# A change to a kernel

A Trainium2 kernel in raw Bass. Each change is traced through the code before it is run; then its result is given, and at the end why.

## The inputs

The reference program's inputs, by name, type and shape:

~~~text
x: float32 [64, 32, 256]
ctx_1024: float32 [64, 257, 256]
mask_Bx1xSxS2_bf0: bool [64, 1, 32, 257]
L0_xattn_q_w: float32 [256, 256]
L0_xattn_q_b: float32 [256]
L0_xattn_k_w: float32 [256, 256]
L0_xattn_k_b: float32 [256]
L0_xattn_v_w: float32 [256, 256]
L0_xattn_v_b: float32 [256]
L0_xattn_o_w: float32 [256, 256]
L0_xattn_o_b: float32 [256]
L0_attn_Wq: float32 [256, 256]
L0_attn_bq: float32 [256]
L0_attn_Wk: float32 [256, 256]
L0_attn_bk: float32 [256]
L0_attn_Wv: float32 [256, 256]
L0_attn_bv: float32 [256]
L0_attn_Wo: float32 [256, 256]
L0_attn_bo: float32 [256]
L0_ffn_weight: float8_e4m3fn [256, 256]
L0_ffn_weight_scale: float32 []
L0_ffn_bias: float32 [256]
L1_xattn_w_q: float32 [256, 256]
L1_xattn_b_q: float32 [256]
L1_xattn_w_k: float32 [256, 256]
L1_xattn_b_k: float32 [256]
L1_xattn_w_v: float32 [256, 256]
L1_xattn_b_v: float32 [256]
L1_xattn_w_o: float32 [256, 256]
L1_xattn_b_o: float32 [256]
L1_attn_gate_w1: float32 [256, 64]
L1_attn_gate_b1: float32 [64]
L1_attn_gate_w2: float32 [64, 32]
L1_attn_gate_b2: float32 [32]
L1_attn_U_w: float32 [256, 32]
L1_attn_V_w: float32 [256, 32]
L1_attn_conv_w: float32 [256, 3]
L1_attn_out_w: float32 [32, 256]
L1_attn_out_b: float32 [256]
L1_ffn_router_w: float32 [256, 8]
L1_ffn_router_b: float32 [8]
L1_ffn_sw1: float32 [256, 512]
L1_ffn_sb1: float32 [512]
L1_ffn_sw2: float32 [512, 256]
L1_ffn_sb2: float32 [256]
L1_ffn_rw1: float32 [8, 256, 512]
L1_ffn_rb1: float32 [8, 512]
L1_ffn_rw2: float32 [8, 512, 256]
L1_ffn_rb2: float32 [8, 256]
~~~

## The kernel

This version passes the check below. Parts that the changes do not touch are left out, as marked.

~~~python
from contextlib import ExitStack
import numpy as np
import concourse.bass as bass
from concourse import mybir
F32 = mybir.dt.float32
F32R = mybir.dt.float32r
BF16 = mybir.dt.bfloat16
I32 = mybir.dt.int32
U8 = mybir.dt.uint8
FP8 = mybir.dt.float8e4
ALU = mybir.AluOpType
ACT = mybir.ActivationFunctionType
AX = mybir.AxisListType
B, S, D = 64, 32, 256
SK = 257
SP = SK + SK % 2
P = 128
NT = B * S // P
BT = P // S
H, DH = 16, 16
G = H // BT
L = BT
LAST = 32 + 2 * G
KC = D // P
U = 4
R, GH = 32, 64
E, HID = 8, 512
HM = HID // P
TG = 4
TOP = 2
SLOTS = (TOP * B * S + E * (P - 1)) // P
SB = 4
EPS = 1e-5
MASKED = -1e30
CAUSAL = -1e9
def build(nc, a):
    with ExitStack() as ctx:
        def sb(name, shape, dt=F32):
            return ctx.enter_context(nc.sbuf_tensor(name, shape, dt))
        def sem(name):
            return ctx.enter_context(nc.semaphore(name))
        x1_weights = ctx.enter_context(ExitStack())
        def x1_sb(name, shape, dt=F32):
            return x1_weights.enter_context(nc.sbuf_tensor(name, shape, dt, side="right"))
        class Scratch(ExitStack):
            def __call__(self, name, shape, dt=F32):
                return self.enter_context(nc.sbuf_tensor(name, shape, dt))
        psum = ctx.enter_context(nc.psum_tensor("psum", [P, 8, 512], F32))
# ... lines 49 to 62 left out
        chain = sem("chain")
        chained = [0]
        passed = {}
        def hold(eng, semaphore, count):
            if eng not in passed:
                passed[eng] = sem(f"passed_{len(passed)}")
            eng.wait_ge(semaphore, count)
            eng.sem_inc(passed[eng], 1)
        def link(dve, ins, n=1):
            ins.then_inc(chain, 1)
            chained[0] += 1
            dve.wait_ge(chain, chained[0])
# ... lines 75 to 85 left out
        def act_sqrt(act, n):
            nc.scalar.preload_act_table(ACT.Sqrt)
            act.wait_ge(var_ready, layers.index(n) + 1)
            nc.scalar.activation(ln_tmp[:, 0, :], ln_mv[:, :, 1], ACT.Sqrt, bias=eps[:, 0:1]).then_inc(sqrt_ready, 1)
# ... lines 90 to 100 left out
        def dve_normalise(t, out):
            return nc.vector.tensor_scalar(out, x[:, t, :], ln_mv[:, t, 0:1], ln_rstd[:, bass.ds(t, 1)],
                                           ALU.subtract, ALU.mult)
        class Small:
            def __init__(self, name, cross):
                self.name, self.cross = name, cross
# ... lines 107 to 126 left out
        def bank(u, k):
            return psum[:, 2 * u + k, :]
        def steps(eng, step):
            for s in range(U):
                step(lambda d: (s - d, (s - d) % U), lambda d: s - d >= 0)
            with eng.Fori(1, NT // U) as i:
                for u in range(U):
                    step(lambda d: (U * i + u - d, (u - d) % U), lambda d: True)
            for s in range(NT, NT + U):
                step(lambda d: (s - d, (s - d) % U), lambda d: s - d < NT)
# ... lines 137 to 256 left out
        def take_heads(src, dst):
            for l in range(L):
                q = slice(S * l, S * l + S)
                v = src[q].rearrange("p k (j l d) -> p l (k j) d", l=L, d=DH)[:, l]
                ins = nc.scalar.copy(dst[q], v.rearrange("p (g b) d -> p g b d", g=G))
            return ins
        def spread_heads(copy, src, dst):
            for r in range(2):
                for rb in range(2):
                    v = src[64 * rb:64 * rb + 64, 0:D].rearrange("p (bb j r q) -> p r bb j q", bb=BT // 2, j=L // 2, r=2)[:, r]
                    w = dst[64 * r:64 * r + 64].rearrange("p j (bb rb) q -> p rb bb j q", rb=2)[:, rb]
                    ins = copy(w, v)
            return ins
# ... lines 270 to 334 left out
        def spread_keys(eng, dst, src):
            return eng.tensor_tensor(
                dst.rearrange("p b (l q) -> p b l q", l=L),
                src.rearrange("p (b q) -> p b q", b=BT).unsqueeze(2).broadcast_to([P, BT, L, S]),
                head_scale[:].unsqueeze(1).unsqueeze(3).broadcast_to([P, BT, L, S]), ALU.mult)
# ... lines 340 to 349 left out
        def row_stats(dve, t, updated, count, stats):
            hold(dve, updated, count)
            nc.vector.bn_stats(bn_out[:, t, :], x[:, t, :]).then_inc(stats, 1)
        def pool_bias(pool, norm_ready, x_biased, bias_ready, b_o):
            pool.wait_ge(bias_ready, 1)
            with pool.Fori(0, NT) as t:
                pool.wait_ge(norm_ready, t + 1)
                nc.gpsimd.tensor_tensor(x[:, t, :], x[:, t, :], b_o, ALU.add).then_inc(x_biased, 1)
# ... lines 358 to 380 left out
        ROUNDS = NT // U
# ... lines 382 to 463 left out
            def normalise(i):
                for u in range(U):
                    t = U * i + u
                    nc.scalar.activation(f8_xn[:, i % 2, u, :], x[:, t, :], ACT.Identity, bias=f8_shift[:, t:t + 1],
                                         scale=ln_rstd[:, t:t + 1]).then_inc(f8["norm_ready"], 1)
            def scale(i):
                act.wait_ge(f8["inv_ready"], i + 1)
                for u in range(U):
                    v = f8_xn[:, i % 2, u, :]
                    nc.scalar.activation(v, v, ACT.Identity, scale=f8_inv[:, u:u + 1]).then_inc(f8["scaled"], 1)
# ... lines 474 to 503 left out
        J = BT * G
# ... lines 505 to 539 left out
        def context_high(act, t, par, k):
            act.wait_ge(x1["ctx_loaded"], 16 * (t + 1))
            nc.scalar.activation(x1_cs[par][0][:, k, :], x1_ctx[:, k, :], ACT.Copy).then_inc(x1["ctx_high"], 1)
        def mask(act, t, par):
            act.wait_ge(x1["mask_loaded"], 16 * (t + 1))
            nc.scalar.activation(x1_mask[par][:, 0:SK], x1_mask8[:], ACT.Copy).then_inc(x1["mask_ready"], 1)
        def queries_high(act, t):
            nc.scalar.activation(x1_qhigh[:].rearrange("p h g c -> p g h c"),
                                 x1_qT[:, :, bass.ds(t * P, P)].rearrange("p g (h c) -> p g h c", h=2),
                                 ACT.Copy).then_inc(x1["q_high"], 1)
# ... lines 550 to 570 left out
        ORDER = [(0, "k0", 1, 0), (1, "k1", 1, 0), (2, "plT", 1, -1), (3, "v", 1, 0),
# ... lines 572 to 574 left out
        PIECES = len(ORDER)
        LEAD = 13
        HJ = J // 2
        STACK = 2 * 32 + HJ
        def kv_bank(n):
            return psum[:, n % 2, :]
        def place(kind, b=0):
            return next(n for n, (_, k, bb, _) in enumerate(ORDER) if (k, bb) == (kind, b))
        def kv_count(n, t):
            return PIECES // 2 * (t + 1) + n // 2 - (LEAD // 2 - n % 2)
        def kv_free(eng, n, t):
            eng.wait_ge(x1[f"kv{n % 2}_free"], kv_count(n, t))
        def kv_done(eng, n, t):
            eng.wait_ge(x1[f"kv{n % 2}_done"], kv_count(n, t))
        def kv_taken(eng, n, t):
            eng.wait_ge(x1[f"kv{n % 2}_free"], kv_count(n, t) + 1)
        def x1_tiles(eng, tile):
            tile(0, 0, False, True, True)
            with eng.Fori(0, (NT - 2) // 2) as i:
                for n in range(2):
                    tile(2 * i + (1 + n), (1 + n) % 2, True, True, True)
            tile(NT - 1, (NT - 1) % 2, True, True, False)
            tile(NT, NT % 2, True, False, False)
        def exact(out, pairs, first, last, **kw):
            for n, (v, w) in enumerate(pairs):
                mm = nc.tensor.matmul(out, v, w, start=(first and n == 0), stop=(last and n == len(pairs) - 1), **kw)
            return mm
        def parts(v, w):
            return ((v[0], w[0]), (v[0], w[1]), (v[1], w[0]))
# ... lines 604 to 637 left out
        def x1_no_piece(pe, n, t):
            kv_free(pe, n, t)
            pe.sem_inc(x1[f"kv{n % 2}_done"], 1)
            pe.sem_inc(x1[f"kv{n % 2}_free"], 1)
# ... lines 642 to 651 left out
            def last_key(t, h):
                kv_taken(pe, place("plT", h), t)
                nc.tensor.matmul(psum[:, 6 + h, :], x1_plT[:], x1_vlbd[:, h, :, :].rearrange("p j d -> p (j d)"),
                                 start=False, stop=True, skip_group_check=True).then_inc(x1["last_done"], 1)
# ... lines 656 to 791 left out
            def inverse(h, n):
                c = slice(h * HJ, (h + 1) * HJ)
                nc.vector.tensor_scalar(x1_void[:, c], x1_nmax[:, c], 1e10, 0.0, ALU.mult, ALU.mult)
                nc.vector.reciprocal(x1_rinv[:, c], x1_sum[:, c]).then_inc(x1["rinv_ready"], 1)
                dve.wait_ge(x1["rinv_ready"], 2 * n + 1)
                nc.vector.tensor_tensor(x1_rinv[:, c], x1_rinv[:, c], x1_void[:, c], ALU.add).then_inc(x1["rinv_ready"], 1)
            def heads(h, n):
                dve.wait_ge(x1["rinv_ready"], 2 * n + 2)
                dve.wait_ge(x1["last_done"], n + 1)
                c = slice(h * HJ, (h + 1) * HJ)
                pick_heads(psum[:, 6 + h:7 + h, :], x1_rinv[:, c], x1_o[:, c, :]).then_inc(x1["heads_ready"], 1)
# ... lines 803 to 851 left out
        def x1_context(pool, t, par):
            high, low = x1_cs[par]
            pool.wait_ge(x1["ctx_high"], KC * (t + 1))
            nc.gpsimd.tensor_tensor(low[:], x1_ctx[:], high[:].bitcast(F32), ALU.subtract).then_inc(x1["ctx_split"], 1)
        def x1_pool(pool):
            def queries(t):
                own = x1_qT[:, :, bass.ds(t * P, P)].rearrange("p g (h c) -> p g h c", h=2)
                hold(pool, x1["q_high"], t + 1)
                nc.gpsimd.tensor_tensor(x1_qlow[:].rearrange("p h g c -> p g h c"), own, x1_qhigh[:].rearrange("p h g c -> p g h c").bitcast(F32),
                                        ALU.subtract).then_inc(x1["q_low"], 1)
# ... lines 862 to 905 left out
        mx = {s: sem(f"mix1_{s}") for s in (
            "weights_loaded", "taps_ready", "bias_ready", "norm_ready", "xT_done", "xT_ready", "huv_done", "h_ready",
            "gate_done", "gate_ready", "sum_ready", "gu_ready", "glob_ready", "out_done", "x_biased", "x_updated", "stats_ready")}
        def turned(u):
            return psum[:, 5 + 2 * (u // 2), (u % 2) * D:(u % 2 + 1) * D]
        def mix_vector(dve):
# ... lines 912 to 920 left out
            def normalise(i):
                if i > 0:
                    dve.wait_ge(mx["xT_done"], U * i)
                for u in range(U):
                    dve_normalise(U * i + u, sm_xn[:, u, :]).then_inc(mx["norm_ready"], 1)
            normalise(0)
            for i in range(ROUNDS):
# ... lines 928 to 930 left out
                dve.wait_ge(mx["huv_done"], i + 1)
                dve.wait_ge(mx["h_ready"], i + 1)
                nc.vector.tensor_tensor_scan(mx_sum[on_u, :], mx_keep[on_v, :], psum[on_v, 1, :], 0.0, ALU.mult,
                                             ALU.add).then_inc(mx["sum_ready"], 1)
# ... lines 935 to 946 left out
        def mix_tensor(pe):
            pe.wait_ge(mx["weights_loaded"], 16 * 8)
            def turn(i):
                for u in range(U):
                    pe.wait_ge(mx["norm_ready"], U * i + u + 1)
                    for k in range(KC):
                        mm = nc.tensor.transpose(turned(u)[:, k * P:(k + 1) * P], sm_xn[:, u, k * P:(k + 1) * P], ident[:])
                    mm.then_inc(mx["xT_done"], 1)
            turn(0)
            pe.wait_ge(mx["taps_ready"], 3 * KC + 4)
            for i in range(ROUNDS):
                xT = mx_xT[i % 2]
                pe.wait_ge(mx["xT_ready"], U * (i + 1))
                for k in range(KC):
                    mm = nc.tensor.matmul(psum[:, 1, :], mx_w[:, k, :], xT[:, 1, k, 1:1 + U * P], start=(k == 0), stop=(k == KC - 1))
                mm.then_inc(mx["huv_done"], 1)
                for u in range(U):
                    if i > 0:
                        pe.wait_ge(mx["x_updated"], U * (i - 1) + u + 1)
                    for k in range(KC):
                        for j in range(3):
                            nc.tensor.matmul(bank(u, 0)[:, k * P:(k + 1) * P], xT[:, j, k, u * P + j:(u + 1) * P + j],
                                             mx_taps[:, k, j, :], start=(k == 0 and j == 0), stop=False, skip_group_check=True)
                    if u == 0:
                        pe.wait_ge(mx["h_ready"], i + 1)
                        nc.tensor.matmul(psum[on_u, 3, :], mx_w2[:], mx_h[:], start=True, stop=True).then_inc(mx["gate_done"], 1)
                        if i + 1 < ROUNDS:
                            turn(i + 1)
                pe.wait_ge(mx["glob_ready"], i + 1)
                for u in range(U):
                    nc.tensor.matmul(bank(u, 0)[:, 0:D], mx_glob[on_u, u * P:(u + 1) * P], mx_wo[on_u, :], start=False, stop=True,
                                     skip_group_check=True).then_inc(mx["out_done"], 1)
        def mix_scalar(act):
            act_sqrt(act, "mix1")
            nc.scalar.preload_act_table(ACT.Sigmoid)
            act.wait_ge(mx["taps_ready"], 3 * KC + 4)
            def take(i):
                for u in range(U):
                    act.wait_ge(mx["xT_done"], U * i + (u // 2 + 1) * 2)
                    for j, (s0, s1) in enumerate(((0, S - 1), (0, S), (1, S))):
                        src = turned(u).rearrange("p (k b s) -> p k b s", k=KC, b=BT)
                        dst = mx_xT[i % 2][:, j, :, 1 + u * P:1 + (u + 1) * P].rearrange("p k (b s) -> p k b s", b=BT)
                        ins = nc.scalar.activation(dst[:, :, :, s0:s1], src[:, :, :, s0:s1], ACT.Copy)
                    ins.then_inc(mx["xT_ready"], 1)
            take(0)
            for i in range(ROUNDS):
                act.wait_ge(mx["huv_done"], i + 1)
                nc.scalar.activation(mx_h[:], psum[0:GH, 1, :], ACT.Relu, bias=mx_b1[:, 0:1]).then_inc(mx["h_ready"], 1)
                act.wait_ge(mx["gate_done"], i + 1)
                nc.scalar.activation(mx_gate[on_u, :], psum[on_u, 3, :], ACT.Sigmoid, bias=mx_b2[on_u, 0:1]).then_inc(mx["gate_ready"], 1)
                if i + 1 < ROUNDS:
                    take(i + 1)
        me_ws = sb("me_ws", [P, 2, 1024])
        me_b1 = sb("me_b1", [P, HM])
        me_b2 = sb("me_b2", [P, D])
        me_rw = sb("me_rw", [P, KC, E])
        me_rb = sb("me_rb", [P, E])
        me_before = sb("me_before", [P, E, E])
        me = {s: sem(f"moe1_{s}") for s in (
            "weights_loaded", "experts_loaded", "lT_done", "lT_ready", "logits_done", "logits_read", "exp_ready", "sel_ready", "counted",
            "slots_ready", "expert_ready", "rows_written", "stored", "mixed")}
        used = {"norm_ready": "norm_ready", "xT_done": "qT_done", "xT_ready": "qT_ready", "up_done": "exponent_ready", "h_ready": "magic_ready", "down_done": "out_done", "acc_ready": "x_updated", "x_biased": "x_biased", "s_biased": "scaled", "s_h_ready": "q_ready", "s_up_done": "amax_ready", "hT_done": "added", "hT_ready": "stats_ready"}
        me.update({s: f8[was] for s, was in used.items()})
        later = {"sT_done": "xT_done", "sT_ready": "xT_ready", "y_done": "out_done", "y_ready": "x_updated"}
        me.update({s: mx[was] for s, was in later.items()})
        def ready(eng, name, n):
            eng.wait_ge(me[name], (NT if name in used or name in later else 0) + n)
        row_loaded = [sem(f"moe1_row_loaded{u}") for u in range(SB)]
        y_stored = [sem(f"moe1_y_stored{u}") for u in range(SB)]
        y_gathered = [sem(f"moe1_y_gathered{gr}") for gr in range(NT // TG)]
        me_rows = nc.dram_tensor("moe1_rows", (SLOTS * P, D), F32).ap()
        me_outs = nc.dram_tensor("moe1_outs", (SLOTS * P, D), F32).ap()
        NG = NT // TG
        PAIRS = U // 2
        def turned_tokens(i, v):
            return psum[:, PAIRS * (i % 2) + v, :]
        def logits():
            return psum[:, 7, 0:NT * E].rearrange("p (t e) -> p t e", t=NT)
        def counts(k):
            return psum[:, 6, k * NT * E:(k + 1) * NT * E]
        def moe_prep_vector(dve):
            dve.wait_ge(me["weights_loaded"], 16 * 11)
            dve_rstd(dve, "moe1")
            for t in range(NT):
                dve_normalise(t, me_xn[:, t, :]).then_inc(me["norm_ready"], 1)
        def moe_prep_tensor(pe):
            pe.wait_ge(me["weights_loaded"], 16 * 11)
            def turn(i):
                for v in range(PAIRS):
                    for n in range(2):
                        t = U * i + 2 * v + n
                        ready(pe, "norm_ready", t + 1)
                        for k in range(KC):
                            mm = nc.tensor.transpose(turned_tokens(i, v)[:, (n * KC + k) * P:(n * KC + k + 1) * P],
                                                     me_xn[:, t, k * P:(k + 1) * P], ident[:])
                    mm.then_inc(me["xT_done"], 1)
            turn(0)
            for i in range(NG):
                if i + 1 < NG:
                    turn(i + 1)
                ready(pe, "xT_ready", PAIRS * (i + 1))
                if i >= 2:
                    pe.wait_ge(me["lT_ready"], i - 1)
                for k in range(KC):
                    mm = nc.tensor.matmul(psum[0:E, 4 + i % 2, :], me_rw[:, k, :], me_xT[:, k, i * U * P:(i + 1) * U * P],
                                          start=(k == 0), stop=(k == KC - 1))
                mm.then_inc(me["lT_done"], 1)
            pe.wait_ge(me["lT_ready"], NG)
            for t in range(NT):
                mm = nc.tensor.transpose(psum[:, 7, t * E:(t + 1) * E], me_lT[:, t * P:(t + 1) * P], ident[0:E, 0:E])
            mm.then_inc(me["logits_done"], 1)
        def moe_prep_scalar(act):
            act_sqrt(act, "moe1")
            def turn(i):
                for v in range(PAIRS):
                    n = PAIRS * i + v
                    ready(act, "xT_done", n + 1)
                    nc.scalar.activation(me_xT[:, :, n * 2 * P:(n + 1) * 2 * P].rearrange("p k (u s) -> p k u s", u=2),
                                         turned_tokens(i, v).rearrange("p (u k s) -> p k u s", u=2, k=KC),
                                         ACT.Copy).then_inc(me["xT_ready"], 1)
            turn(0)
            for i in range(NG):
                if i + 1 < NG:
                    turn(i + 1)
                act.wait_ge(me["lT_done"], i + 1)
                nc.scalar.activation(me_lT[:, i * U * P:(i + 1) * U * P], psum[0:E, 4 + i % 2, :], ACT.Copy).then_inc(me["lT_ready"], 1)
            act.wait_ge(me["logits_read"], 1)
            nc.scalar.activation(me_pr[:], me_pr[:], ACT.Exp).then_inc(me["exp_ready"], 1)
        def moe_gates(dve):
            wide = [P, NT, E]
            dve.wait_ge(me["logits_done"], 1)
            link(dve, nc.vector.tensor_tensor(me_pr[:], logits(), me_rb[:].unsqueeze(1).broadcast_to(wide), ALU.add))
            link(dve, nc.vector.tensor_reduce(me_st[:], me_pr[:], AX.X, ALU.max))
            nc.vector.tensor_tensor(me_pr[:], me_pr[:], me_st[:].unsqueeze(2).broadcast_to(wide), ALU.subtract).then_inc(me["logits_read"], 1)
            dve.wait_ge(me["exp_ready"], 1)
            link(dve, nc.vector.tensor_reduce(me_st[:], me_pr[:], AX.X, ALU.add))
            link(dve, nc.vector.reciprocal(me_st[:], me_st[:]))
            link(dve, nc.vector.tensor_tensor(me_pr[:], me_pr[:], me_st[:].unsqueeze(2).broadcast_to(wide), ALU.mult))
            full = [P, NT, E, E]
            mine, other = me_pr[:].unsqueeze(3).broadcast_to(full), me_pr[:].unsqueeze(2).broadcast_to(full)
            link(dve, nc.vector.tensor_tensor(me_cmp, other, mine, ALU.is_equal))
            link(dve, nc.vector.tensor_tensor(me_cmp, me_cmp, me_before[:].unsqueeze(1).broadcast_to(full), ALU.mult))
            link(dve, nc.vector.tensor_tensor(me_cmp2, other, mine, ALU.is_gt))
            link(dve, nc.vector.tensor_tensor(me_cmp, me_cmp, me_cmp2, ALU.add))
            link(dve, nc.vector.tensor_reduce(me_rank[:], me_cmp, AX.X, ALU.add))
            nc.vector.tensor_scalar(me_sel[:].rearrange("p e t -> p t e"), me_rank[:], 2.0, None, ALU.is_lt).then_inc(me["sel_ready"], 1)
            for c in range(TOP):
                link(dve, nc.vector.tensor_scalar(me_pick[:, c], me_rank[:], float(c), None, ALU.is_equal))
        def moe_slots(dve):
            dve.wait_ge(me["counted"], 1)
            wide = [P, E, NT]
            before, count = (counts(k).rearrange("p (e t) -> p e t", e=E) for k in range(2))
            link(dve, nc.vector.tensor_tensor_scan(me_run[:].rearrange("p e t -> p (e t)"), me_keep[:], counts(1), 0.0, ALU.mult, ALU.add))
            link(dve, nc.vector.tensor_scalar(me_whole[:], me_run[:, :, NT - 1], float(P - 1), None, ALU.add))
            link(dve, nc.vector.tensor_scalar(me_whole[:], me_whole[:], B * S * TOP - P, None, ALU.bitwise_and))
            link(dve, nc.vector.tensor_copy(me_size[:], me_whole[:]))
            link(dve, nc.vector.tensor_tensor_scan(me_end[:], me_one[:], me_size[:], 0.0, ALU.mult, ALU.add))
            link(dve, nc.vector.tensor_tensor(me_size[:], me_end[:], me_size[:], ALU.subtract))
            link(dve, nc.vector.tensor_tensor(me_run[:], me_run[:], me_size[:].unsqueeze(2).broadcast_to(wide), ALU.add))
            link(dve, nc.vector.tensor_tensor(me_run[:], me_run[:], count, ALU.subtract))
            link(dve, nc.vector.tensor_tensor(me_run[:], me_run[:], before, ALU.add))
            both = [P, TOP, NT, E]
            link(dve, nc.vector.tensor_tensor(me_prod[:], me_pick[:],
                                              me_run[:].rearrange("p e t -> p t e").unsqueeze(1).broadcast_to(both), ALU.mult))
            link(dve, nc.vector.tensor_reduce(me_slot_f[:], me_prod[:], AX.X, ALU.add))
            nc.vector.tensor_copy(me_slot[:], me_slot_f[:]).then_inc(me["slots_ready"], 1)
            tiles = [1, SLOTS, E]
            link(dve, nc.vector.tensor_tensor(me_past[:], me_end[0:1].unsqueeze(1).broadcast_to(tiles),
                                              me_first[0:1].unsqueeze(2).broadcast_to(tiles), ALU.is_le))
            link(dve, nc.vector.tensor_reduce(me_owner_f[:], me_past[:], AX.X, ALU.add))
            nc.vector.tensor_scalar(me_owner[:], me_owner_f[:], float(E - 1), None, ALU.min).then_inc(me["expert_ready"], 1)
            link(dve, nc.vector.tensor_tensor(me_prod[:], me_pick[:], me_pr[:].unsqueeze(1).broadcast_to(both), ALU.mult))
            link(dve, nc.vector.tensor_reduce(me_gate[:], me_prod[:], AX.X, ALU.add))
        def shared_psum(gr, tau):
            return psum[:, 4 + tau // 2, (tau % 2) * D:(tau % 2) * D + D]
        def shared_tensor(pe, groups):
            def up(gr):
                for m in range(HM):
                    if gr > 0:
                        ready(pe, "h_ready", HM * (gr - 1) + m + 1)
                    for k in range(KC):
                        mm = nc.tensor.matmul(psum[:, m, :], me_ws[:, 0, k * HID + m * P:k * HID + (m + 1) * P],
                                              me_xT[:, k, gr * TG * P:(gr + 1) * TG * P], start=(k == 0), stop=(k == KC - 1))
                    mm.then_inc(me["up_done"], 1)
            def down(gr):
                if gr > 0:
                    ready(pe, "acc_ready", TG * gr)
                for m in range(HM):
                    ready(pe, "h_ready", HM * gr + m + 1)
                    for tau in range(TG):
                        mm = nc.tensor.matmul(shared_psum(gr, tau), me_h[:, gr % 2, m, tau * P:(tau + 1) * P],
                                              me_ws[:, 1, m * D:(m + 1) * D], start=(m == 0 and tau % 2 == 0),
                                              stop=(m == HM - 1), skip_group_check=True)
                mm.then_inc(me["down_done"], 1)
            up(groups[0])
            up(groups[1])
            for gr in groups:
                if gr == 0:
                    count_tokens(pe)
                down(gr)
                if gr + 2 in groups:
                    up(gr + 2)
        def count_tokens(pe):
            pe.wait_ge(me["sel_ready"], 1)
            for k in range(2):
                mm = nc.tensor.matmul(psum[:, 6, k * NT * E:(k + 1) * NT * E], me_count[:, k, :],
                                      me_sel[:].rearrange("p e t -> p (e t)"), start=(k == 0), stop=(k == 1), skip_group_check=True)
            mm.then_inc(me["counted"], 1)
        def shared_scalar(act, groups):
            for gr in groups:
                for m in range(HM):
                    if gr > 1:
                        ready(act, "down_done", gr - 1)
                    ready(act, "up_done", HM * gr + m + 1)
                    nc.scalar.activation(me_h[:, gr % 2, m, :], psum[:, m, :], ACT.Gelu, bias=me_b1[:, m:m + 1]).then_inc(me["h_ready"], 1)
        def shared_vector(dve, groups):
            for gr in groups:
                ready(dve, "down_done", gr + 1)
                ready(dve, "x_biased", TG * (gr + 1))
                for tau in range(TG):
                    t = TG * gr + tau
                    nc.vector.tensor_tensor(x[:, t, :], shared_psum(gr, tau), x[:, t, :], ALU.add).then_inc(me["acc_ready"], 1)
        def expert_of(eng, i):
            return eng.value_load(me_owner[0:1, i:i + 1], min_val=0, max_val=E - 1)
        def slot_tensor(pe):
            pe.wait_ge(me["expert_ready"], 1)
            pe.wait_ge(me["experts_loaded"], 16 * (E + 2))
            ready(pe, "h_ready", HM * NG)
            ready(pe, "acc_ready", NT)
            def turn(i):
                pe.wait_ge(row_loaded[i % SB], 16 * (i // SB + 1))
                if i >= 2:
                    ready(pe, "sT_ready", i - 1)
                for k in range(KC):
                    mm = nc.tensor.transpose(psum[:, 4 + i % 2, k * P:(k + 1) * P], me_row[:, i % SB, k * P:(k + 1) * P], ident[:])
                mm.then_inc(me["sT_done"], 1)
            turn(0)
            e = expert_of(pe, 0)
            for i in range(SLOTS + 1):
                if i > 0:
                    ready(pe, "s_h_ready", i)
                    if i > 2:
                        ready(pe, "hT_ready", i - 2)
                    for m in range(HM):
                        mm = nc.tensor.transpose(psum[:, 2 + (i - 1) % 2, m * P:(m + 1) * P], me_sh[:, (i - 1) % 2, m * P:(m + 1) * P], ident[:])
                    mm.then_inc(me["hT_done"], 1)
                if i < SLOTS:
                    ready(pe, "sT_ready", i + 1)
                    if i >= 2:
                        ready(pe, "s_biased", i - 1)
                    for k in range(KC):
                        w = me_w[:, bass.ds(e, 1), 0, k * HID:(k + 1) * HID].rearrange("p e c -> p (e c)")
                        mm = nc.tensor.matmul(psum[:, i % 2, :], me_sT[:, i % 2, k, :], w, start=(k == 0), stop=(k == KC - 1))
                    mm.then_inc(me["s_up_done"], 1)
                if i > 0:
                    ready(pe, "hT_ready", i)
                    if i > 2:
                        ready(pe, "y_ready", i - 2)
                    for m in range(HM):
                        w = me_w[:, bass.ds(own, 1), 1, m * D:(m + 1) * D].rearrange("p e c -> p (e c)")
                        mm = nc.tensor.matmul(psum[:, 6 + (i - 1) % 2, 0:D], me_hT[:, (i - 1) % 2, m, :], w, start=(m == 0), stop=(m == HM - 1))
                    mm.then_inc(me["y_done"], 1)
                own = e
                if i + 1 < SLOTS:
                    turn(i + 1)
                    e = expert_of(pe, i + 1)
        def slot_scalar(act):
            def turn(i):
                ready(act, "sT_done", i + 1)
                if i >= 2:
                    ready(act, "s_up_done", i - 1)
                nc.scalar.activation(me_sT[:, i % 2].rearrange("p k s -> p (k s)"), psum[:, 4 + i % 2, 0:D], ACT.Copy).then_inc(me["sT_ready"], 1)
            turn(0)
            for i in range(SLOTS):
                if i + 1 < SLOTS:
                    turn(i + 1)
                ready(act, "s_biased", i + 1)
                if i >= 2:
                    ready(act, "hT_done", i - 1)
                nc.scalar.activation(me_sh[:, i % 2, :], me_sb[:, i % 2, :], ACT.Gelu).then_inc(me["s_h_ready"], 1)
        def slot_vector(dve):
            dve.wait_ge(me["expert_ready"], 1)
            dve.wait_ge(me["experts_loaded"], 16 * (E + 2))
            e = expert_of(dve, 0)
            for i in range(SLOTS + 1):
                if i < SLOTS:
                    ready(dve, "s_up_done", i + 1)
                    if i >= 2:
                        ready(dve, "s_h_ready", i - 1)
                    b = me_eb1[:, bass.ds(e, 1), :].rearrange("p e c -> p (e c)")
                    nc.vector.tensor_tensor(me_sb[:, i % 2, :], psum[:, i % 2, :], b, ALU.add).then_inc(me["s_biased"], 1)
                if i > 0:
                    ready(dve, "y_done", i)
                    if i > SB:
                        dve.wait_ge(y_stored[(i - 1) % SB], 16 * ((i - 1) // SB))
                    b = me_eb2[:, bass.ds(own, 1), :].rearrange("p e c -> p (e c)")
                    nc.vector.tensor_tensor(me_y[:, (i - 1) % SB, :], psum[:, 6 + (i - 1) % 2, 0:D], b, ALU.add).then_inc(me["y_ready"], 1)
                own = e
                if i + 1 < SLOTS:
                    e = expert_of(dve, i + 1)
                if i < SLOTS:
                    ready(dve, "hT_done", i + 1)
                    if i >= 2:
                        ready(dve, "y_done", i - 1)
                    nc.vector.tensor_copy(me_hT[:, i % 2].rearrange("p m s -> p (m s)"), psum[:, 2 + i % 2, :]).then_inc(me["hT_ready"], 1)
        def mix_experts(dve, tokens):
            for t in tokens:
                dve.wait_ge(y_gathered[t // TG], 16 * TOP * TG)
                link(dve, nc.vector.scalar_tensor_tensor(out=x[:, t, :], in0=me_got[:, 0, t, :], scalar=me_gate[:, 0, t:t + 1], in1=x[:, t, :],
                                               op0=ALU.mult, op1=ALU.add))
                nc.vector.scalar_tensor_tensor(out=x[:, t, :], in0=me_got[:, 1, t, :], scalar=me_gate[:, 1, t:t + 1], in1=x[:, t, :],
                                               op0=ALU.mult, op1=ALU.add).then_inc(me["mixed"], 1)
        def moe_pool(pool):
            pool.wait_ge(me["weights_loaded"], 16 * 11)
            for t in range(NT):
                ready(pool, "norm_ready", t + 1)
                nc.gpsimd.tensor_tensor(x[:, t, :], x[:, t, :], me_b2[:], ALU.add).then_inc(me["x_biased"], 1)
            pool.wait_ge(me["slots_ready"], 1)
            for t in range(NT):
                for c in range(TOP):
                    nc.gpsimd.indirect_dma_start(me_rows, bass.IndirectOffsetOnAxis(me_slot[:, c, t:t + 1], 0), me_xn[:, t, :],
                                                 None).then_inc(me["rows_written"], 16)
            for u in range(SB):
                pool.wait_ge(y_stored[u], 16 * len(range(u, SLOTS, SB)))
            for t in range(NT):
                for c in range(TOP):
                    nc.gpsimd.indirect_dma_start(me_got[:, c, t, :], None, me_outs,
                                                 bass.IndirectOffsetOnAxis(me_slot[:, c, t:t + 1], 0)).then_inc(y_gathered[t // TG], 16)
        def moe_sync(sp):
            sp.wait_ge(mx["norm_ready"], 1)
            sp.wait_ge(mx["xT_done"], 1)
            sp.wait_ge(mx["xT_ready"], 1)
            sp.wait_ge(mx["x_biased"], 1)
            for dst, src in ((me_keep, "keep"), (me_one, "one"), (me_first, "first"), (me_count, "count")):
                sp.dma_start(dst[:], a[f"moe1_{src}"]).then_inc(me["weights_loaded"], 16)
            for e in range(E):
                sp.dma_start(me_w[:, e], a["moe1_w"][e]).then_inc(me["experts_loaded"], 16)
            for dst, src in ((me_eb1, "eb1"), (me_eb2, "eb2")):
                sp.dma_start(dst[:], a[f"moe1_{src}"]).then_inc(me["experts_loaded"], 16)
            sp.wait_ge(me["rows_written"], 16 * TOP * NT)
            def load(i):
                if i >= SB:
                    ready(sp, "sT_done", i - SB + 1)
                sp.dma_start(me_row[:, i % SB, :], me_rows[i * P:(i + 1) * P, :]).then_inc(row_loaded[i % SB], 16)
            for i in range(SB):
                load(i)
            for i in range(SLOTS):
                if i + SB < SLOTS:
                    load(i + SB)
                ready(sp, "y_ready", i + 1)
                sp.dma_start(me_outs[i * P:(i + 1) * P, :], me_y[:, i % SB, :]).then_inc(y_stored[i % SB], 16)
            for gr in range(NG):
                sp.wait_ge(me["mixed"], TG * (gr + 1))
                sp.dma_start(out_tiles[:, TG * gr:TG * (gr + 1), :], x[:, TG * gr:TG * (gr + 1), :]).then_inc(me["stored"], 16)
            sp.wait_ge(me["stored"], 16 * NG)
        with Scratch() as scratch:
            for c in smalls:
                c.w_qkv = scratch(f"{c.name}_w_qkv", [P, KC, 3 * D])
                c.w_o = scratch(f"{c.name}_w_o", [P, KC, D])
                c.b_qk = scratch(f"{c.name}_b_qk", [P, 2 * D])
                c.b_v = scratch(f"{c.name}_b_v", [P, KC, P])
                c.b_o = scratch(f"{c.name}_b_o", [P, D])
            sm_xT = scratch("sm_xT", [P, U, KC, P])
            sm_cT = scratch("sm_cT", [P, U, KC, P])
            sm_qk = scratch("sm_qk", [P, U, 2, D])
            sm_cosd = scratch("sm_cosd", [P, 2, D])
            sm_sind = scratch("sm_sind", [P, 2, D])
            sm_vbd = scratch("sm_vbd", [P, U, G, BT, 64])
            sm_kbd = scratch("sm_kbd", [P, U, KC, BT, P])
            sm_qT = scratch("sm_qT", [P, U, KC, P])
            sm_p = scratch("sm_p", [P, U, BT * G, S])
            sm_max = scratch("sm_max", [P, U, BT * G])
            sm_sum = scratch("sm_sum", [P, U, BT * G])
            sm_rinv = scratch("sm_rinv", [P, U, BT * G])
            sm_pT = scratch("sm_pT", [P, U, BT * G, S])
            sm_o = scratch("sm_o", [P, U, BT * G, DH])
            sm_oT = scratch("sm_oT", [P, U, KC, BT, S])
            f8_xn = scratch("f8_xn", [P, 2, U, D])
            f8_magic = scratch("f8_magic", [P, U, D])
            f8_q = scratch("f8_q", [P, U, D], BF16)
            f8_qT = scratch("f8_qT", [P, U, KC, P], BF16)
            f8_amax = scratch("f8_amax", [P, U])
            f8_scale = scratch("f8_scale", [P, U])
            f8_inv = scratch("f8_inv", [P, U])
            f8_total = scratch("f8_total", [P, 2, U])
            f8_shift = scratch("f8_shift", [P, NT])
            f8_int = scratch("f8_int", [P, KC * D], I32)
            f8_mag = scratch("f8_mag", [P, KC * D], I32)
            f8_high = scratch("f8_high", [P, KC * D])
            f8_byte = scratch("f8_byte", [P, KC * D], U8)
        with Scratch() as scratch:
            x1_xT = scratch("x1_xT", [P, KC, U * P])
            x1_qT = scratch("x1_qT", [P, G, NT * P])
            x1_mask = [scratch(f"x1_mask{n}", [P, SP], BF16) for n in range(2)]
            x1_wks = [scratch(f"x1_wk{n}", [P, KC, D], F32R) for n in ("h", "l")]
            x1_wvs = [scratch(f"x1_wv{n}", [P, KC, D], F32R) for n in ("h", "l")]
            x1_cs = [[scratch(f"x1_ctx{par}{n}", [P, KC, BT * SP + LAST], F32R) for n in ("h", "l")] for par in range(2)]
            x1_qhigh = scratch("x1_qhigh", [P, 2, G, 2 * S], F32R)
            x1_qlow = scratch("x1_qlow", [P, 2, G, 2 * S], F32R)
            x1_qh = scratch("x1_qh", [P, 2, G, 2, P], F32R)
            x1_ql = scratch("x1_ql", [P, 2, G, 2, P], F32R)
            x1_k = scratch("x1_k", [P, 2, G, SP], F32R)
            x1_v = scratch("x1_v", [P, 2, 2, D])
# ... lines 1350 to 1366 left out
            mx_gu = scratch("mx_gu", [GH + R, U * P])
            mx_glob = scratch("mx_glob", [GH + R, U * P])
        x1_weights.close()
        with Scratch() as scratch:
            me_xT = scratch("me_xT", [P, KC, NT * P])
            me_h = scratch("me_h", [P, 2, HM, TG * P])
            me_xn = scratch("me_xn", [P, NT, D])
            me_w = scratch("me_w", [P, E, 2, 1024])
            me_eb1 = scratch("me_eb1", [P, E, HID])
            me_eb2 = scratch("me_eb2", [P, E, D])
            me_count = scratch("me_count", [P, 2, P])
            me_keep = scratch("me_keep", [P, E * NT])
            me_one = scratch("me_one", [P, E])
            me_first = scratch("me_first", [P, SLOTS])
            me_pr = scratch("me_pr", [P, NT, E])
            me_st = scratch("me_st", [P, NT])
            me_rank = scratch("me_rank", [P, NT, E])
            me_sel = scratch("me_sel", [P, E, NT])
            me_pick = scratch("me_pick", [P, TOP, NT, E])
            me_prod = scratch("me_prod", [P, TOP, NT, E])
            me_run = scratch("me_run", [P, E, NT])
            me_whole = scratch("me_whole", [P, E], I32)
            me_size = scratch("me_size", [P, E])
            me_end = scratch("me_end", [P, E])
            me_slot_f = scratch("me_slot_f", [P, TOP, NT])
            me_slot = scratch("me_slot", [P, TOP, NT], mybir.dt.uint32)
            me_gate = scratch("me_gate", [P, TOP, NT])
            me_past = scratch("me_past", [1, SLOTS, E])
            me_owner_f = scratch("me_owner_f", [1, SLOTS])
            me_owner = scratch("me_owner", [1, SLOTS], I32)
            me_row = scratch("me_row", [P, SB, D])
            me_sT = scratch("me_sT", [P, 2, KC, P])
            me_sb = scratch("me_sb", [P, 2, HID])
            me_sh = scratch("me_sh", [P, 2, HID])
            me_hT = scratch("me_hT", [P, 2, HM, P])
            me_y = scratch("me_y", [P, SB, D])
            me_lT = me_h[0:E, 0].rearrange("e m s -> e (m s)")
            me_cmp, me_cmp2 = (v[:].rearrange("p a (t e f) -> p (a t) e f", e=E, f=E) for v in (me_sb, me_sh))
        with Scratch() as scratch:
            scratch("me_shared", [P, KC * NT * P + 2 * HM * TG * P])
            me_got = scratch("me_got", [P, TOP, NT, D])
        block = ctx.enter_context(nc.Block())
        @block.sync
        def _(sp):
            for i in range(NT // U):
                sp.dma_start(x[:, U * i:U * (i + 1), :], x_tiles[:, U * i:U * (i + 1), :]).then_inc(x_loaded[i], 16)
            for dst, src in ((ident, "ident"), (eps, "eps"), (head_scale, "head_scale"), (rope_cos, "rope_cos"),
                             (rope_sin, "rope_sin"), (causal, "causal"), (hide, "hide"),
                             (row_pick, "row_pick")):
                sp.dma_start(dst[:], a[src]).then_inc(consts_loaded, 16)
            sp.dma_start(f8_bits[:], a["ffn0_w"]).then_inc(f8["weights_loaded"], 16)
            sp.dma_start(f8_ws[:], a["ffn0_ws"]).then_inc(f8["weights_loaded"], 16)
            sp.dma_start(f8_bias[:], a["ffn0_bias"]).then_inc(f8["weights_loaded"], 16)
            for c in smalls:
                for w, dst in (("w_qkv", c.w_qkv), ("w_o", c.w_o), ("b_qk", c.b_qk), ("b_v", c.b_v), ("b_o", c.b_o)):
                    sp.dma_start(dst[:], a[f"{c.name}_{w}"]).then_inc(c.weights_loaded, 16)
                if c.cross:
                    for u in range(U):
                        sp.dma_start(sm_cT[:, u], a["ctx32"][u]).then_inc(c.ctx_loaded[u], 16)
                    with sp.Fori(1, NT // U) as i:
                        for u in range(U):
                            hold(sp, sm["v_done"], U * (i - 1) + u + 1)
                            sp.dma_start(sm_cT[:, u], a["ctx32"][U * i + u]).then_inc(c.ctx_loaded[u], 16)
            for dst, src in ((x1_wq, "wq"), (x1_wk, "wk"), (x1_wv, "wv"), (x1_wo, "wo"), (x1_bq, "bq"), (x1_bk, "bk"),
                             (x1_bv, "bv"), (x1_bo, "bo")):
                sp.dma_start(dst[:], a[f"xattn1_{src}"]).then_inc(x1["weights_loaded"], 16)
            for dst, src in ((mx_w[:], "w"), (mx_b1[:], "b1"), (mx_w2[:], "w2"), (mx_b2[on_u, :], "b2"), (mx_conv[:], "conv"),
                             (mx_wo[on_u, :], "wo"), (mx_bo[:], "bo"), (mx_keep[on_v, :], "keep")):
                sp.dma_start(dst, a[f"mix1_{src}"]).then_inc(mx["weights_loaded"], 16)
            for dst, src in ((me_ws, "ws"), (me_b1, "b1"), (me_b2, "b2"), (me_rw, "rw"), (me_rb, "rb"), (me_before, "before")):
                sp.dma_start(dst[:], a[f"moe1_{src}"]).then_inc(me["weights_loaded"], 16)
            sp.dma_start(me_rows.rearrange("(p n) (k c) -> p (n k) c", p=P, c=P),
                         ident[:].unsqueeze(1).broadcast_to([P, SLOTS * KC, P])).then_inc(me["weights_loaded"], 16)
            sp.dma_start(x1_ctx[:], a["ctx"][0]).then_inc(x1["ctx_loaded"], 16)
            sp.dma_start(x1_mask8[:], a["mask"][0]).then_inc(x1["mask_loaded"], 16)
            with sp.Fori(1, NT) as t:
                hold(sp, x1["ctx_split"], t)
                sp.dma_start(x1_ctx[:], a["ctx"][t]).then_inc(x1["ctx_loaded"], 16)
                hold(sp, x1["mask_ready"], 1 + t)
                sp.dma_start(x1_mask8[:], a["mask"][t]).then_inc(x1["mask_loaded"], 16)
            moe_sync(sp)
        @block.tensor
        def _(pe):
            for s in (x1["xT_done"],):
                pe.sem_inc(s, 1)
            pe.wait_ge(consts_loaded, 16 * 8)
            pe.wait_ge(consts_cast, 3)
            small_tensor(pe, small["xattn0"])
            small_tensor(pe, small["attn0"])
            ffn_tensor(pe)
            x1q_tensor(pe)
            x1_tensor(pe)
            mix_tensor(pe)
            moe_prep_tensor(pe)
            shared_tensor(pe, range(NG))
            slot_tensor(pe)
        @block.scalar
        def _(act):
            act.wait_ge(consts_loaded, 16 * 8)
            small_scalar(act, small["xattn0"])
            small_scalar(act, small["attn0"])
            ffn_scalar(act)
            x1q_scalar(act)
            x1_scalar(act)
            mix_scalar(act)
            moe_prep_scalar(act)
            nc.scalar.preload_act_table(ACT.Gelu)
            shared_scalar(act, range(NG))
            slot_scalar(act)
        @block.vector
        def _(dve):
            for s in (sm["stats_ready"],):
                dve.sem_inc(s, 1)
            for i in range(NT // U):
                dve.wait_ge(x_loaded[i], 16)
                for t in range(U * i, U * (i + 1)):
                    nc.vector.bn_stats(bn_out[:, t, :], x[:, t, :]).then_inc(x_stats, 1)
            dve.wait_ge(x_stats, NT)
            dve.wait_ge(consts_loaded, 16 * 8)
            dve_variance(dve)
            ffn_weights(dve)
            small_vector(dve, small["xattn0"])
            dve_variance(dve)
            small_vector(dve, small["attn0"])
            dve_variance(dve)
            ffn_vector(dve)
            dve_variance(dve)
            x1q_vector(dve)
            x1_vector(dve)
            dve_variance(dve)
            mix_vector(dve)
            dve_variance(dve)
            moe_prep_vector(dve)
            moe_gates(dve)
            moe_slots(dve)
            shared_vector(dve, range(NG))
            slot_vector(dve)
            mix_experts(dve, range(NT))
        @block.gpsimd
        def _(pool):
            pool.sem_inc(x1["mask_ready"], 1)
            nc.gpsimd.memset(sm_vbd[:], 0.0).then_inc(sm_zeroed, 1)
            pool.wait_ge(consts_loaded, 16 * 8)
            nc.gpsimd.tensor_copy(ident_b[:], ident[:]).then_inc(consts_cast, 1)
            nc.gpsimd.tensor_copy(causal_b[:], causal[:]).then_inc(consts_cast, 1)
            nc.gpsimd.tensor_copy(hide_b[:], hide[:]).then_inc(consts_cast, 1)
            for c in smalls:
                small_pool(pool, c)
            ffn_pool(pool)
            x1_pool_weights(pool)
            x1_context(pool, 0, 0)
            pool_bias(pool, x1["norm_ready"], x1["x_biased"], x1["bias_ready"], x1_bo[:])
            x1_pool(pool)
            pool_bias(pool, mx["norm_ready"], mx["x_biased"], mx["taps_ready"], mx_bo[:])
            moe_pool(pool)
def layout(inputs):
    f = {k: np.asarray(v) for k, v in inputs.items()}
    out = {}
    rows = lambda w: np.ascontiguousarray(w.reshape(KC, P, -1).transpose(1, 0, 2))
    wide = lambda v: np.ascontiguousarray(np.broadcast_to(v.reshape(1, -1), (P, v.size)))
    heads = lambda w, order=range(G): np.ascontiguousarray(
        w.reshape(G, 2, 2, DH, -1)[list(order)].transpose(2, 0, 3, 1, 4).reshape(P, KC, -1))
    parity = [g for r in range(2) for g in range(r, G, 2)]
    half = np.array([h * DH + d for h in range(H) for d in list(range(0, DH, 2)) + list(range(1, DH, 2))])
    out["x"] = f["x"].reshape(B * S, D)
    ctx = f["ctx_1024"].reshape(NT, BT, SK, KC, P).transpose(0, 4, 3, 1, 2)
    pairs = np.concatenate([ctx, ctx[..., 2 * SK - SP:SK]], axis=-1)
    last = np.repeat(ctx[..., SK - 1], G, axis=-1)
    last = [last[..., :2 * G]] * (32 // (2 * G)) + [last[..., 2 * G:]]
    out["ctx"] = np.concatenate([pairs.reshape(NT, P, KC, BT * SP), *last], axis=-1)
    out["ctx32"] = np.ascontiguousarray(
        ctx[..., :S].reshape(NT, P, KC, BT * S))
    out["mask"] = f["mask_Bx1xSxS2_bf0"].reshape(NT, P, SK)
    for name, q, k, v, o, perm in (
            ("xattn0", "L0_xattn_q", "L0_xattn_k", "L0_xattn_v", "L0_xattn_o", slice(None)),
            ("attn0", "q", "k", "v", "o", half)):
        if name == "xattn0":
            w = [f[f"{n}_w"].T for n in (q, k, v, o)]
            b = [f[f"{n}_b"] for n in (q, k, v, o)]
        else:
            w = [f[f"L0_attn_W{n}"] for n in (q, k, v, o)]
            b = [f[f"L0_attn_b{n}"] for n in (q, k, v, o)]
        out[f"{name}_w_qkv"] = rows(np.concatenate([w[0][:, perm], w[1][:, perm], w[2]], axis=1))
        out[f"{name}_w_o"] = heads(w[3], parity)
        out[f"{name}_b_qk"] = wide(np.concatenate([b[0][perm], b[1][perm]]))
        out[f"{name}_b_v"] = np.ascontiguousarray(np.broadcast_to(heads(b[2], parity), (P, KC, P)))
        out[f"{name}_b_o"] = wide(b[3])
    out["ffn0_w"] = rows(f["L0_ffn_weight"].view(np.uint8).T).reshape(P, KC * D)
    out["ffn0_ws"] = np.ascontiguousarray(np.broadcast_to(f["L0_ffn_weight_scale"].reshape(1, 1), (P, 1)))
    out["ffn0_bias"] = wide(f["L0_ffn_bias"])
    for n in "qkv":
        out[f"xattn1_w{n}"] = rows(f[f"L1_xattn_w_{n}"].T)
    out["xattn1_wo"] = heads(f["L1_xattn_w_o"].T)
    out["xattn1_bq"] = np.ascontiguousarray(f["L1_xattn_b_q"].reshape(KC, P).T)
    out["xattn1_bk"] = np.ascontiguousarray(f["L1_xattn_b_k"].reshape(KC, P).T)
    out["xattn1_bv"] = np.ascontiguousarray(np.broadcast_to(heads(f["L1_xattn_b_v"]), (P, KC, P)))
    out["xattn1_bo"] = wide(f["L1_xattn_b_o"])
    out["mix1_w"] = rows(np.concatenate([f["L1_attn_gate_w1"], f["L1_attn_U_w"], f["L1_attn_V_w"]], axis=1))
    out["mix1_b1"] = f["L1_attn_gate_b1"].reshape(GH, 1)
    out["mix1_w2"] = f["L1_attn_gate_w2"]
    out["mix1_b2"] = f["L1_attn_gate_b2"].reshape(R, 1)
    out["mix1_conv"] = rows(f["L1_attn_conv_w"])
    out["mix1_wo"] = f["L1_attn_out_w"]
    out["mix1_bo"] = wide(f["L1_attn_out_b"])
    w1 = np.concatenate([f["L1_ffn_rw1"], f["L1_ffn_sw1"][None]]).reshape(E + 1, KC, P, HID).transpose(0, 2, 1, 3)
    w2 = np.concatenate([f["L1_ffn_rw2"], f["L1_ffn_sw2"][None]]).reshape(E + 1, HM, P, D).transpose(0, 2, 1, 3)
    w = np.concatenate([w1.reshape(E + 1, P, 1, KC * HID), w2.reshape(E + 1, P, 1, HM * D)], axis=2)
    out["moe1_w"], out["moe1_ws"] = w[:E], w[E]
    out["moe1_b1"] = np.ascontiguousarray(f["L1_ffn_sb1"].reshape(HM, P).T)
    out["moe1_b2"] = wide(f["L1_ffn_sb2"])
    out["moe1_eb1"] = wide(f["L1_ffn_rb1"]).reshape(P, E, HID)
    out["moe1_eb2"] = wide(f["L1_ffn_rb2"]).reshape(P, E, D)
    out["moe1_rw"] = rows(f["L1_ffn_router_w"])
    out["moe1_rb"] = wide(f["L1_ffn_router_b"])
    out["moe1_keep"] = wide(np.tile((np.arange(NT) != 0).astype(np.float32), E))
    out["moe1_one"] = np.ones((P, E), np.float32)
    out["moe1_first"] = wide(P * np.arange(SLOTS, dtype=np.float32))
    out["moe1_count"] = np.stack([np.triu(np.ones((P, P), np.float32), 1), np.ones((P, P), np.float32)], axis=1)
    p = np.arange(P)
    out["ident"] = np.eye(P, dtype=np.float32)
    out["eps"] = np.full((P, 1), EPS, np.float32)
    out["head_scale"] = (((p[:, None] // DH) % L == np.arange(L)[None]) * DH ** -0.5).astype(np.float32)
    freqs = 1.0 / 10000.0 ** (np.arange(DH // 2) / (DH // 2))
    ang = (p % S)[:, None] * freqs[None]
    out["rope_cos"] = np.concatenate([np.cos(ang), np.cos(ang)], 1).astype(np.float32)
    out["rope_sin"] = np.concatenate([-np.sin(ang), np.sin(ang)], 1).astype(np.float32)
    out["causal"] = np.where(np.arange(S)[None] > (p % S)[:, None], CAUSAL, 0.0).astype(np.float32)
    own = np.where(np.eye(P) > 0, MASKED, 0.0).reshape(P, BT, 1, S)
    out["hide"] = np.broadcast_to(own, (P, BT, L, S)).astype(np.float32)
    out["row_pick"] = np.zeros((2 * 32 + 2 * G, 2 * G), np.float32)
    for row in range(3):
        out["row_pick"][32 * row:32 * row + 2 * G] = np.eye(2 * G)
# ... lines 1599 to 1602 left out
def kernel(**inputs):
# ... lines 1604 to 1608 left out
    for name, v in arrays.items():
        args[name] = nc.dram_tensor(f"in_{name}", v.shape, mybir.dt.from_np(v.dtype), kind="ExternalInput").ap()
    args["out"] = nc.dram_tensor("out_x", (B * S, D), F32, kind="ExternalOutput").ap()
# ... lines 1612 to 1615 left out
~~~

## The check

Each version is built for the chip and then run in the instruction-level simulator with its race detector on. The run must end, and the outputs must be finite and agree with the reference within bounds. A version can fail by a data race, a semaphore race, a deadlock, NaN or inf, wrong values, a read of memory that it has not written, or a refusal by the build. The simulator fills memory that was never written with NaN and refuses most reads of bytes that still belong to an earlier tile.

## Change 1, to the kernel above

~~~diff
--- before.py
+++ after.py
@@ -1138,6 +1138,9 @@
                                               me_ws[:, 1, m * D:(m + 1) * D], start=(m == 0 and tau % 2 == 0),
                                               stop=(m == HM - 1), skip_group_check=True)
                 mm.then_inc(me["down_done"], 1)
+            if groups[0] > 0:
+                ready(pe, "s_biased", SLOTS)
+                ready(pe, "y_ready", SLOTS)
             up(groups[0])
             up(groups[1])
             for gr in groups:
@@ -1171,8 +1174,8 @@
         def slot_tensor(pe):
             pe.wait_ge(me["expert_ready"], 1)
             pe.wait_ge(me["experts_loaded"], 16 * (E + 2))
-            ready(pe, "h_ready", HM * NG)
-            ready(pe, "acc_ready", NT)
+            ready(pe, "h_ready", HM * NG // 2)
+            ready(pe, "acc_ready", NT // 2)
             def turn(i):
                 pe.wait_ge(row_loaded[i % SB], 16 * (i // SB + 1))
                 if i >= 2:
@@ -1458,8 +1461,9 @@
             x1_tensor(pe)
             mix_tensor(pe)
             moe_prep_tensor(pe)
-            shared_tensor(pe, range(NG))
+            shared_tensor(pe, range(NG // 2))
             slot_tensor(pe)
+            shared_tensor(pe, range(NG // 2, NG))
         @block.scalar
         def _(act):
             act.wait_ge(consts_loaded, 16 * 8)
@@ -1471,8 +1475,9 @@
             mix_scalar(act)
             moe_prep_scalar(act)
             nc.scalar.preload_act_table(ACT.Gelu)
-            shared_scalar(act, range(NG))
+            shared_scalar(act, range(NG // 2))
             slot_scalar(act)
+            shared_scalar(act, range(NG // 2, NG))
         @block.vector
         def _(dve):
             for s in (sm["stats_ready"],):
@@ -1499,9 +1504,12 @@
             moe_prep_vector(dve)
             moe_gates(dve)
             moe_slots(dve)
-            shared_vector(dve, range(NG))
+            shared_vector(dve, range(NG // 2))
             slot_vector(dve)
-            mix_experts(dve, range(NT))
+            mix_experts(dve, range(0, NT // 2))
+            for gr in range(NG // 2, NG):
+                shared_vector(dve, [gr])
+                mix_experts(dve, range(TG * gr, TG * (gr + 1)))
         @block.gpsimd
         def _(pool):
             pool.sem_inc(x1["mask_ready"], 1)
~~~

### Trace

1. The hunks, in order.
 - `shared_tensor`: when `groups[0] > 0`, two PE waits on `s_biased` and `y_ready`, each at SLOTS above its base. They precede `up` into PSUM banks 0-3.
 - `slot_tensor`: the waits on `h_ready` and `acc_ready` are halved.
 - Tensor block: `shared_tensor` runs over `range(NG // 2)`, then `slot_tensor`, then `shared_tensor` over the other half.
 - Scalar block: the same split around `slot_scalar`. It touches `me_h`, `h_ready` and `up_done`.
 - Vector block: half of `shared_vector`, then `slot_vector`, then `mix_experts(0..NT//2)`, then per group `shared_vector(dve, [gr])` followed by `mix_experts` on the same four tokens. It touches `x`, `me_got`, `acc_ready`, `mixed` and `y_gathered`.

2. Constants. NT = 64*32/128 = 16 and NG = 4. SLOTS = (4096 + 8*127)//128 = 5112//128 = 39. HM = 4, TG = 4. The halves are groups 0,1 and 2,3. The new thresholds are `HM * NG // 2` = 8 and `NT // 2` = 8. Names in `used` and `later` get a base of 16.

3. First PE half. `up(0)` fills banks 0-3. `up(1)` waits for `h_ready` 1..4. At gr = 0 `count_tokens` writes bank 6, then `down(0)` writes banks 4 and 5. `gr + 2 in groups` is false for 2 in range(0,2), so `down(1)` follows, behind `acc_ready` 4. Scalar supplies 8 `h_ready` and vector supplies 8 `acc_ready`. Both `slot_tensor` thresholds are therefore reachable, and they cover exactly the reads of banks 0-3 (group 1 activations) and banks 4-5 (group 1 adds). Banks 6 and 7 sit behind `expert_ready`, which the DVE signals after its `counts` reads.

4. Second PE half. Are the slot stage's banks free before `up(2)`? Banks 0 and 1 are read by the adds into `me_sb`; the new wait `ready(pe, "s_biased", SLOTS)` covers all 39. Banks 2 and 3 are read by `tensor_copy` into `me_hT`; at i = 39 PE waited `ready(pe, "hT_ready", i)` = 39, the last one. Banks 4 and 5 are read by the scalar copy into `me_sT`; at i = 38 PE waited `sT_ready` 39. Banks 6 and 7 are not used by groups 2 and 3, and `y_ready` 39 is waited for anyway. No PSUM reader remains open.

5. Can `y_ready` 39 fail to come? DVE at i = 39 waits `y_done` 39, which PE increments in its own i = 39 trip, before the new wait. It also waits `y_stored[2]` at 16*9 = 144. SP's stores for slots 2, 6, ..., 34 are nine, each behind an earlier `y_ready`. No cycle.

6. Scalar second half. Group 2 waits `down_done` 1 before overwriting `me_h[:, 0]`, and `up_done` 9..12. `up(2)` waits `h_ready` 5..8, already met. `up(3)` waits `h_ready` 9..12, produced by scalar group 2. Group 3 waits `down_done` 2, from `down(1)`, already made. `down(2)` waits `acc_ready` 8 and `h_ready` 9..12; `down(3)` waits `acc_ready` 12, produced by `shared_vector(dve, [2])`. In between DVE also runs `mix_experts(8..11)`, which waits on `y_gathered[2]`; that depends on Pool and `y_stored`, not on PE's second half. No deadlock.

7. Do the late reads of `me_xT` and the late use of `me_h` meet another buffer? `me_got` is placed after `me_shared`, whose free size is 2*16*128 + 2*4*4*128 = 4096 + 4096 = 8192 floats. `me_xT` takes 4096 and `me_h` takes 4096. So `me_got` starts where `me_xn` starts and spares both. Its 8192 floats cover `me_xn` (4096) and 4096 floats of `me_w`. Those are last read by the scatters and slot matmuls, which the chain `rows_written`, `row_loaded`, `y_done`, `y_ready`, `y_stored` puts before the gathers. The added overlap in time is harmless. `me_ws` and `me_b1` come from `sb`, outside the scratch areas.

8. DVE, first half of the tokens. `shared_vector` writes x[:, 0..7]; `mix_experts(0..7)` reads them later. What orders a read behind a write on the same engine? PE waits `acc_ready` 8 at the top of `slot_tensor`, then produces `s_up_done`, and DVE waits `s_up_done`. That closes tokens 0..7.

9. DVE, group 2. The order on the queue is: wait `down_done` 3, wait `x_biased` 12, then four
 `nc.vector.tensor_tensor(x[:, t, :], shared_psum(gr, tau), x[:, t, :], ALU.add).then_inc(me["acc_ready"], 1)`
 for t = 8, 9, 10, 11. Then for t = 8 comes `dve.wait_ge(y_gathered[t // TG], 16 * TOP * TG)` = 128, and `scalar_tensor_tensor(out=x[:, t, :], ..., in1=x[:, t, :])`. Does any wait between stand for the adds' completion? `y_gathered[2]` is incremented by Pool's indirect DMAs, which depend on `y_stored` and not on `acc_ready` 9..12. `link` waits only after its own instruction has been issued. `mix_experts` contains no wait on `acc_ready`. So the read and overwrite of x[:, 8] follow the add to x[:, 8] with no semaphore between them.

10. Does another engine carry the order? PE waits `acc_ready` 12 in `down(3)`, but its result, `down_done` 4, is first waited for by DVE in `shared_vector(dve, [3])`, after the mix of tokens 8..11. Before the change, PE's `acc_ready` NT at the head of `slot_tensor` carried the order for all 16 tokens through `s_up_done`; the halved wait carries it for 8 only. Group 3 is worse: nobody waits for `acc_ready` 13..16, and x[:, 12] is consumed right after its group's adds.

11. Is queue order enough? The Trainium skill (VectorE, the DRAIN section) says the pipeline flush does not make a same-engine read after write safe, and that a semaphore is needed. It also measures that one intervening DVE op removes the stale read; here the adds for 9, 10 and 11 stand between, so the values on silicon may be right. That is a timing observation, though, not a recorded order. The code itself waits at other such edges: `link` between the two `scalar_tensor_tensor` of a token, and `rinv_ready` waited for by its own engine in `inverse`. A race detector working from semaphores finds the add's write of x[:, 8] and the next read unordered. After the first `link`, the later tokens stand behind a completed later DVE instruction, so token 8 (then 12) is the exposed one.

12. Remaining places. Stores of `x` wait `mixed` 4*(gr+1), incremented in token order. `x_biased` is complete from Pool early. Each semaphore keeps one incrementing engine, so counts stay unambiguous. Operands are the old instructions with unchanged shapes, and no buffer is added.

13. Weighing. PSUM reuse, `me_h` rotation, aliasing and progress all close. The one fault is the unordered DVE write and read of x[:, 8] between `shared_vector(dve, [2])` and `mix_experts(8..11)`, and in the same way of x[:, 12] in group 3, present on every schedule. The forecast is a data race report on `x`. The residual doubt is whether the detector accepts in-order execution with three instructions between.

Verdict before the run: it fails with a data race (chance of passing: 13 in 100).

### Result

The version failed with a data race.

~~~text
RaceCondition: Single-core race (core 0)
READ(x) without proper synchronization with prior op WRITE(x) which is DVE instruction #2114, but this READ is only synchronized with DVE instructions through #2112.
Prior Instruction I-10748 : DVE TensorTensor wait:S[ffn0_x_biased]>=28 out=[dt.float32@x_set+2048:[[4096, 128], [1, 256]]] in=[dt.float32@psum_set+2048:[[4096, 128], [1, 256]], dt.float32@x_set+2048:[[4096, 128], [1, 256]]] op=AluOpType.add  update:S[ffn0_x_updated]++1
Current Instruction I-10753 : DVE TensorScalarPtr wait:S[moe1_y_gathered2]>=128 out=[dt.float32@x_set+2048:[[4096, 128], [1, 256]]] in=[dt.float32@me_got_set+2048:[[8192, 128], [1, 256]], dt.float32@me_gate_set+8:[[32, 128], [1, 1]], dt.float32@x_set+2048:[[4096, 128], [1, 256]]] op0=AluOpType.mult reverse0=False op1=AluOpType.add reverse1=False apply_transpose=False is_tensor_scalar_addr=False is_scalar_tensor_tensor=True is_tensor_tensor_scan=False negate_second_output=False  update:S[chain]++1
~~~

## Trying a fix

Step 9 found it: the WRITE, DVE #2114 (I-10748), is token 8's add at `x` offset 2048 = 8*256; the READ, I-10753, waits only for `moe1_y_gathered2` 128. DVE must wait for its own group's `acc_ready`; placed inside the loop, the wait also mends group 3.

~~~diff
--- before.py
+++ after.py
@@ -1510,4 +1510,5 @@
             for gr in range(NG // 2, NG):
                 shared_vector(dve, [gr])
+                ready(dve, "acc_ready", TG * (gr + 1))
                 mix_experts(dve, range(TG * gr, TG * (gr + 1)))
         @block.gpsimd
~~~

With base 16 the waits ask for 28 and 32, exactly the totals after each group's four adds, which precede the wait on the same queue. No later increment can run ahead of it, so no semaphore race or deadlock should follow. Tokens 0 to 7 keep their order through PE. The remaining risk is a second race that this one hid, in the split stages or in the aliased buffers; the printed waits appear to close those. Chance of passing: 91 in 100.

The patched version passed the check.

The run confirms that waiting for each group's four adds before its mix clears the race and that the split ends with correct values; the patched version was not run on a chip. The patch cures the fault and keeps the whole split. That 28 and 32 are exact totals rests on `x_updated` standing at 16 when this stage begins; the FFN lines that bring it there are left out, but the unchanged waits use the same base. Group 3's wait, inside the same loop, was not tested apart from group 2's.

## Why change 1 failed

The message and the Trainium skill (VectorE, the DRAIN section) give the rule: queue order does not make a same-engine read after write safe. Before the change, PE's `ready(pe, "acc_ready", NT)` preceded every `s_up_done` that DVE waits for, so all 16 adds were ordered. The skill also measures that one intervening DVE op removes the stale read; that was not measured on these operands, so whether a chip would read token 8 stale here, with three adds between, is not known.

The trace in hindsight. Steps 9 and 10 decided it: `mix_experts` has no wait on `acc_ready`, and the PE route through `s_up_done` now ends with token 7. The result settles the doubt left in step 13: the detector does not accept in-order issue with three adds between. Token 12 in group 3, named in step 11, has the same shape, though the message reports only token 8; the patched version covers it with the same line. Step 12 is too broad where it says that each semaphore keeps one incrementing engine: ACT's `scale` and DVE's `slot_vector` both increment `f8["scaled"]`, in different stages; the change adds no engine to it. The PSUM reuse, `me_h` rotation and `me_got` placement findings of steps 4, 6 and 7 agree with the patched version, which passed with all of them unchanged.

To carry over. When a wait on another engine is lowered or moved, list the pairs of accesses it ordered, directly or through other semaphores, pairs on one engine such as DVE included, and check that some chain of completion waits, or an explicit drain, still orders each pair.
